# A change to a kernel

A Trainium2 kernel in raw Bass. Each change is traced through the code before it is run; then its result is given, and at the end why.

## The inputs

From the reference program:

~~~python
kernel_name = 'mk_decoder_postln_d1_seqx_r4_c090d8'
~~~

The reference program's inputs, by name, type and shape:

~~~text
x: float32 [4, 512, 512]
ctx_2048: float32 [4, 64, 512]
L0_attn_Wq: float32 [512, 512]
L0_attn_Wk: float32 [512, 512]
L0_attn_Wv: float32 [512, 512]
L0_attn_Wo: float32 [512, 512]
L0_xattn_ln_w: float32 [512]
L0_xattn_ln_b: float32 [512]
L0_xattn_wq: float32 [2048, 512]
L0_xattn_wq_scale: float32 []
L0_xattn_q_in_scale: float32 [512]
L0_xattn_wqx: float32 [2048, 512]
L0_xattn_wqx_scale: float32 []
L0_xattn_qx_in_scale: float32 [512]
L0_xattn_wk: float32 [1024, 512]
L0_xattn_wk_scale: float32 []
L0_xattn_k_in_scale: float32 [512]
L0_xattn_wv: float32 [1024, 512]
L0_xattn_wv_scale: float32 []
L0_xattn_v_in_scale: float32 [512]
L0_xattn_w_kv_x: float32 [2048, 512]
L0_xattn_qln_w: float32 [128]
L0_xattn_qln_b: float32 [128]
L0_xattn_kln_w: float32 [128]
L0_xattn_kln_b: float32 [128]
L0_xattn_qxln_w: float32 [128]
L0_xattn_qxln_b: float32 [128]
L0_xattn_kxln_w: float32 [128]
L0_xattn_kxln_b: float32 [128]
L0_xattn_wproj: float32 [512, 4096]
L0_xattn_proj_w_scale: float32 []
L0_xattn_proj_in_scale: float32 []
L0_xattn_proj_smooth: float32 [4096]
L0_ffn_w_gate_up: float32 [4096, 512]
L0_ffn_w_down: float32 [512, 2048]
~~~

## The kernel

This version passes the check below. Parts that the changes do not touch are left out, as marked.

~~~python
from contextlib import ExitStack
import concourse.bass as bass
from concourse import mybir
F32 = mybir.dt.float32
F16 = mybir.dt.float16
BF16 = mybir.dt.bfloat16
U16 = mybir.dt.uint16
ALU = mybir.AluOpType
ACT = mybir.ActivationFunctionType
AX = mybir.AxisListType
RADD = bass.bass_isa.ReduceOp.add
RMAX = bass.bass_isa.ReduceOp.max
P = 128
NB = 4
S = 512
D = 512
KT = D // P
ST = S // P
NG = 8
SC = 64
F = 2048
FT = F // P
EPS = 1e-5
# ... lines 24 to 26 left out
INT_ROUND = 1.5 * 2.0 ** 23
Q, QX, K, V = range(4)
WPART = ((Q,), (QX,), (K, V))
WCOL = {Q: 0, QX: 256, K: 512, V: 640}
WIDE = {Q: 256, QX: 256, K: P, V: P}
WABS = 1024
NABS1, NABS = 2 * F * D // (P * WABS), 3 * F * D // (P * WABS)
NCH = 12
TURN = {(28, 2): 0, (28, 3): 1, (29, 1): 2, (29, 2): 3, (29, 3): 4, (30, 1): 5, (30, 2): 6, (30, 3): 7,
        (31, 0): 8, (31, 1): 9, (31, 2): 10, (31, 3): 11}
KVPART = ((0,), (1, 2), (3,), ())
class Chain:
    def __init__(self, eng, sem):
        self.eng, self.sem, self.base, self.n = eng, sem, 0, 0
    def do(self, ins):
        ins.then_inc(self.sem, 1)
        self.n += 1
    def sync(self):
        self.eng.wait_ge(self.sem, self.base + self.n)
def build(nc, a, out):
    ctx = ExitStack()
    with ctx:
        def sem(name):
            return ctx.enter_context(nc.semaphore(name))
        def sb(stack, name, shape, dt=F32):
            return stack.enter_context(nc.sbuf_tensor(name, shape, dt))
        bank = [ctx.enter_context(nc.psum_tensor(f"bank{i}", [P, 512], F32)) for i in range(8)]
        S0, S1, T0, T1, OB, P0, P1, MB = bank
        SB_, TB_ = [S0, S1], [T0, T1]
# ... lines 56 to 78 left out
        CPOW = cst[:, 4, 0:7]
# ... lines 80 to 82 left out
        wsc = sb(ctx, "wsc", [P, 2])
        winv = sb(ctx, "winv", [P, 2])
# ... lines 85 to 90 left out
        bnA = sb(ctx, "bnA", [P, ST, 6])
        vE = sb(ctx, "vE", [P, ST])
        rstd = sb(ctx, "rstd", [P, ST])
        yb = sb(ctx, "yb", [P, 2, D], BF16)
        terms = sb(ctx, "terms", [P, 4, D], BF16)
        ymag, yck, ysum = terms[:, 0, :], terms[:, 1:3, :], terms[:, 3, :]
        stageAB = ExitStack()
        XQ = sb(stageAB, "XQ", [P, NB, 4, KT, S], BF16)
        stA = ExitStack()
        Wq, Wk, Wv, Wo = (sb(stA, f"W{c}", [P, KT, D]) for c in "qkvo")
        xT = sb(stA, "xT", [P, 2, KT, S])
        qm = sb(stA, "qm", [P, ST, D])
        kA = sb(stA, "kA", [P, ST, D])
# ... lines 104 to 111 left out
        wst = sb(stB, "wst", [P, 2, KT, 256])
        wqs = sb(stB, "wqs", [P, 2, 2, KT, 512], F16)
# ... lines 114 to 121 left out
        KV = sb(stB, "KV", [P, 2, ST, 256])
        kn = sb(stB, "kn", [P, ST, P])
        kxr = sb(stB, "kxr", [P, P])
        VB = sb(stB, "VB", [P, 4, 256])
# ... lines 126 to 139 left out
        wa = sb(stB, "wa", [P, WABS])
# ... lines 141 to 143 left out
        wgu = sb(stC, "wgu", [P, KT, 2 * F], BF16)
        wdn = sb(stC, "wdn", [P, FT, D], BF16)
# ... lines 146 to 165 left out
        names = """small_loaded x_loaded w_loadedq w_loadedk w_loadedv w_loadedo ctx_loaded
# ... lines 167 to 171 left out
            maxA_ready pA_scaled yA_added varA_ready rstdA_ready xn_ready xq_ready
            scores_made proj_q_made proj_kv_made kvx_made av_made pt_made qt_made kt_made kxt_made
            xs_made pxt_made out_made
            max_ready exp_done raw_out kv_out kvx_out qt_out kt_out kxt_out ob_out pt_out pxt_out xexp_done
            bn_ready stats_ready nq_ready pr_scaled xs_sub px_scaled cq_ready acc_done
            wh_ready wl_ready wp_ready vx_cleared vx_copied
            abs_loaded abs_made abs_ready absum_ready tern_scaled tern_int tern_made
            xi_added xi_made xit_made xit_out gu_made silu_done h_made hr_added hb_ready ht_made ht_out dn_made y_ready
            varX_ready varY_ready rstdX_ready rstdY_ready xn_done yo_ready""".split()
        s = {n: sem(n) for n in names}
        chunk_loaded = [sem(f"chunk_loaded{i}") for i in range(2)]
        out_stored = [sem(f"out_stored{i}") for i in range(2)]
        wst_loaded = [sem(f"wst_loaded{i}") for i in range(2)]
        xt_loaded = [sem(f"xt_loaded{i}") for i in range(2)]
        block = ctx.enter_context(nc.Block())
        TT = NB * NG
        def tern(c):
            if c < 8:
                return wgu[:, c // 2, (c % 2) * F:(c % 2 + 1) * F]
            return wdn[:, (c - 8) * 4:(c - 7) * 4, :].rearrange("p k n -> p (k n)")
        def stage(c):
            if c % 2 == 0:
                return wst[:, :, :, :].rearrange("p s k n -> p (s k n)")
            return wqs[:, 0, :, :, :].rearrange("p a k n -> p (a k n)").bitcast(F32)
        def split_weights(g, c, k):
            if c in (K, V):
                lo = WCOL[c] - WCOL[K]
                return whk[:, k, lo:lo + P], wlk[:, k, lo:lo + P]
            lo = WCOL[c]
            return wqs[:, g % 2, 0, k, lo:lo + 256], wqs[:, g % 2, 1, k, lo:lo + 256]
        def staged(part, c, k):
            lo = WCOL[c] - WCOL[WPART[part % 3][0]]
            return wst[:, part % 2, k, lo:lo + WIDE[c]]
        def ktile(ap):
            return ap.rearrange("(k p) n -> p k n", p=P)
        @block.sync
        def _(sp):
            def load_xT(b, slot):
                sp.dma_start(xT[:, slot], a["xT"][b].rearrange("(k p) n -> p k n", p=P)).then_inc(xt_loaded[slot], 16)
            load_xT(0, 0)
            sp.dma_start(Wq[:], ktile(a["Wq"])).then_inc(s["w_loadedq"], 16)
            sp.dma_start(Wk[:], ktile(a["Wk"])).then_inc(s["w_loadedk"], 16)
            sp.dma_start(Wv[:], ktile(a["Wv"])).then_inc(s["w_loadedv"], 16)
            for dst, name in ((lnc[:], "lnc"), (insc[:], "insc"), (hln[:], "hln"), (scal[:], "scal"), (smT[:].rearrange("p g c -> p (g c)"), "smooth")):
                sp.dma_start(dst, a[name]).then_inc(s["small_loaded"], 16)
            sp.dma_start(Wo[:], ktile(a["Wo"])).then_inc(s["w_loadedo"], 16)
            for b in range(NB):
                sp.dma_start(x1[:, b * ST:(b + 1) * ST], a["x"][b].rearrange("(t p) n -> p t n", p=P)).then_inc(s["x_loaded"], 16)
# ... lines 220 to 223 left out
            sp.wait_ge(s["yA_made"], ST * NB)
            sp.dma_start(cT[:], ktile(a["ctxT"])).then_inc(s["ctx_loaded"], 16)
            def load_proj(part):
                if part >= 2:
                    sp.wait_ge(s["wl_ready"], 2 * (part - 1))
                lo = WCOL[WPART[part % 3][0]]
                sp.dma_start(wst[:, part % 2], ktile(a["wcat"][part // 3])[:, :, lo:lo + 256]).then_inc(wst_loaded[part % 2], 16)
            def load_context(g):
                if g:
                    sp.wait_ge(s["kvx_made"], 2 * g)
                sp.dma_start(wkx[:], a["wkvx"][g].rearrange("(k p) n -> p k n", p=P)).then_inc(s["wkx_loaded"], 16)
            def load_out(g):
                if g:
                    sp.wait_ge(s["wp_ready"], g)
                sp.dma_start(wpst[:], a["wproj"][g].rearrange("(k p) n -> p k n", p=P)).then_inc(s["wpst_loaded"], 16)
            def copy_vx(u):
                even, odd = (2 * u) % 4, (2 * u + 1) % 4
                sp.wait_ge(s["kvx_out"], u + 1)
                sp.dma_start(VB[SC:P, even, P:2 * P], VB[0:SC, even, 0:P]).then_inc(s["vx_copied"], 16)
                sp.dma_start(VB[0:SC, odd, 0:P], VB[SC:P, odd, P:2 * P]).then_inc(s["vx_copied"], 16)
            abs1 = a["wgu"].rearrange("(n r) (c w) -> n (r c) w", n=NABS1, w=WABS)
            abs2 = a["wdn"].rearrange("(n q r) w -> n q (r w)", n=NABS - NABS1, q=P)
            def load_abs(n):
                if n:
                    sp.wait_ge(s["abs_made"], n)
                sp.dma_start(wa[:], abs1[n] if n < NABS1 else abs2[n - NABS1]).then_inc(s["abs_loaded"], 16)
            def load_chunk(c):
                if c < 2:
                    sp.wait_ge(s["wl_ready"], 6 * NG)
                    sp.wait_ge(s["proj_q_made"], 4 * (TT - 4))
                else:
                    sp.wait_ge(s["tern_int"], c - 1)
                dst = stage(c)
                if c < 8:
                    src = ktile(a["wgu"])[:, c // 2, (c % 2) * F:(c % 2 + 1) * F]
                else:
                    src = ktile(a["wdn"])[:, (c - 8) * 4:(c - 7) * 4, :]
                    dst = dst.rearrange("p (k n) -> p k n", k=4)
                sp.dma_start(dst, src).then_inc(chunk_loaded[c % 2], 16)
            load_proj(0)
            load_proj(1)
            load_context(0)
            load_proj(2)
            load_out(0)
            copy_vx(0)
# ... lines 269 to 272 left out
            for n in range(TT):
                g, b = n // NB, n % NB
                if b % 2 and n + 1 < TT:
                    copy_vx((n + 1) // 2)
                if b == 0 and g + 1 < NG:
                    load_out(g + 1)
                if b == 1 and g + 1 < NG:
                    load_context(g + 1)
                if n + 1 < NABS:
                    load_abs(n + 1)
                if n == TT - 5:
                    load_chunk(0)
                    load_chunk(1)
                for st in range(ST):
                    if (n, st) in TURN and TURN[n, st] + 2 < NCH:
                        load_chunk(TURN[n, st] + 2)
                if b < 3 and 3 * (g + 1) + b + 2 < 3 * NG:
                    load_proj(3 * (g + 1) + b + 2)
            ov = out.rearrange("b (t p) n -> (b t) p n", p=P)
            sp.wait_ge(s["yo_ready"], 1)
            sp.dma_start(ov[0], yo[:, 0]).then_inc(out_stored[0], 16)
            sp.wait_ge(s["yo_ready"], 2)
# ... lines 295 to 302 left out
        def _(pe):
            mm = nc.tensor.matmul
            def product(dst, lhs, rhs, n=KT):
                for k in range(n):
                    ins = mm(dst, lhs(k), rhs(k), start=(k == 0), stop=(k == n - 1))
                return ins
            def turn_xn(b):
                for k in range(KT):
                    if k == 0:
                        pe.wait_ge(s["xn_ready"], ST * b + ST)
                        pe.wait_ge(s["mA_out"], KT * b + KT)
                    for t in range(ST):
                        ins = nc.tensor.transpose(bank[4 + k][:, t * P:(t + 1) * P], xn[:, t, k * P:(k + 1) * P], identf[:])
                    ins.then_inc(s["xA_turned"], 1)
# ... lines 317 to 352 left out
            turn_xn(NB - 1)
            def project(dst, c, n, j):
                b = n % NB
                for k in range(KT):
                    for m, w in enumerate(split_weights(n // NB, c, k)):
                        ins = mm(dst, XQ[:, b, c, k, j * P:(j + 1) * P], w,
                                 start=(k == 0 and m == 0), stop=(k == KT - 1 and m == 1))
                return ins
            def proj_q(n, j):
                for i, c in enumerate((Q, QX)):
                    if n % NB == 0 and j == 0:
                        pe.wait_ge(s["wl_ready"], 6 * (n // NB) + 2 * (i + 1))
                    ins = project(P0[:, 256 * i:256 * i + 256], c, n, j)
                ins.then_inc(s["proj_q_made"], 1)
# ... lines 367 to 379 left out
            def kvx(u):
                for k in range(KT):
                    ins = mm(P1[:, 0:256], cT[:, k, (u % 2) * P:(u % 2 + 1) * P], wkx[:, k, :], start=(k == 0), stop=(k == KT - 1))
                ins.then_inc(s["kvx_made"], 1)
            def turn_q(n, j):
                pe.wait_ge(s["nq_ready"], 4 * n + j + 1)
                for h in range(4):
                    ins = nc.tensor.transpose(MB[:, h * P:(h + 1) * P], nq[:, j % 2, h * P:(h + 1) * P], identf[:])
                ins.then_inc(s["qt_made"], 1)
            def turn_k(n):
                pe.wait_ge(s["nq_ready"], 4 * n + 3)
                for t in range(ST):
                    ins = nc.tensor.transpose(MB[:, t * P:(t + 1) * P], kn[:, t, :], identf[:])
                ins.then_inc(s["kt_made"], 1)
            def turn_kx(n):
                pe.wait_ge(s["ident_set"], 2)
                pe.wait_ge(s["nq_ready"], 4 * n + 1)
                pe.wait_ge(s["kv_out"], 3 * n + 3)
                nc.tensor.transpose(P1[:, 256:256 + P], kxn[:, :], identf[:]).then_inc(s["kxt_made"], 1)
# ... lines 399 to 412 left out
            def turn_x(t, par):
                pe.wait_ge(s["xi_made"], t + 1)
                if par or not (isinstance(t, int) and t == 0):
                    pe.wait_ge(s["xit_out"], t)
                for k in range(KT):
                    ins = nc.tensor.transpose(MBh[:, k * P:(k + 1) * P], xib[:, k * P:(k + 1) * P], identb[:])
                ins.then_inc(s["xit_made"], 1)
            def project_out(T):
                pe.wait_ge(s["cq_ready"], T + 1)
                for c in range(4):
                    ins = mm(P0[:, :], cq[:, T % 2, c * P:(c + 1) * P], wp[:, c, :], start=(c == 0), stop=(c == 3))
                ins.then_inc(s["out_made"], 1)
# ... lines 425 to 443 left out
            def pair(g, b, first, last):
                n = 4 * g + b
                nxt = not (last and b == 3)
                for st in range(ST):
                    T = 4 * n + st
# ... lines 449 to 464 left out
                    def next_proj():
                        if T >= 3:
                            pe.wait_ge(s["acc_done"], T - 2)
                        if st < 3:
                            proj_kv(n + 1, st)
                        pe.wait_ge(s["raw_out"], 4 * n + 4 + st)
                        proj_q(n + 1, st)
# ... lines 472 to 504 left out
                    if st and T >= 2:
                        if b == 0 and st == 2:
                            pe.wait_ge(s["wp_ready"], g + 1)
                        if T >= 3:
                            pe.wait_ge(s["acc_done"], T - 2)
                        pe.wait_ge(s["raw_out"], 4 * n + 4 + (st + 1 if nxt else 0))
                        project_out(T - 2)
                    if st == 3 and nxt:
# ... lines 513 to 544 left out
            LT = 4 * TT
            def gate_up(t, par, j, first):
                if j == 0:
                    pe.wait_ge(s["xit_out"], t + 1)
                for half in range(2):
                    dst = bank[(2 * j + half) % 4]
                    if j >= 2 or not first:
                        if half == 0:
                            pe.wait_ge(s["silu_done"], 4 * t + (j - 1))
                        else:
                            pe.wait_ge(s["h_made"], 4 * t + (j - 1))
                    col = half * F + j * D
                    for k in range(KT):
                        ins = mm(dst[:], xiT[:, t % 3, k, :], wgu[:, k, col:col + D], start=(k == 0), stop=(k == KT - 1))
                    ins.then_inc(s["gu_made"], 1)
            def turn_h(t, u):
                pe.wait_ge(s["hb_ready"], 4 * t + 2 * u + 2)
                if t:
                    pe.wait_ge(s["ht_out"], 2 * t + (u - 1))
                half = bank[4 + u][:, :].bitcast(BF16)
                for c in range(8):
                    ins = nc.tensor.transpose(half[:, c * P:(c + 1) * P], hb[:, (8 * u + c) * P:(8 * u + c + 1) * P], identb[:])
                ins.then_inc(s["ht_made"], 1)
            def down(t):
                if t:
                    pe.wait_ge(s["y_ready"], t)
                for c in range(FT):
                    if c % 8 == 0:
                        pe.wait_ge(s["ht_out"], 2 * t + c // 8 + 1)
                    ins = mm(bank[6][:], hT[:, c, :], wdn[:, c, :], start=(c == 0), stop=(c == FT - 1))
                ins.then_inc(s["dn_made"], 1)
            NT = NB * ST
            av(LT - 1)
            pe.wait_ge(s["acc_done"], LT - 2)
            project_out(LT - 2)
            turn_x(1, 1)
            pe.wait_ge(s["tern_made"], 8)
            gate_up(0, 0, 0, True)
            gate_up(0, 0, 1, True)
            pe.wait_ge(s["acc_done"], LT - 1)
            project_out(LT - 1)
            gate_up(0, 0, 2, True)
            gate_up(0, 0, 3, True)
            pe.wait_ge(s["tern_made"], 12)
            pe.wait_ge(s["acc_done"], LT)
            pe.wait_ge(s["ob_out"], LT)
            for t in range(NT):
                for j in range(4):
                    if t + 1 < NT:
                        gate_up(t + 1, (t + 1) % 2, j, False)
# ... lines 595 to 600 left out
        def _(act):
            act_f = nc.scalar.activation
            def copy(dst, src):
                return act_f(dst, src, ACT.Copy)
            def x_out(b):
                for k in range(KT):
                    act.wait_ge(s["xA_turned"], KT * b + k + 1)
                    for c in range(4):
                        act_f(XQ[:, b, c, k, :], bank[4 + k][:], ACT.Identity, bias=rowsc[:, 1, c, k:k + 1],
                              scale=rowsc[:, 0, c, k:k + 1]).then_inc(s["xA_out"], 1)
            act.wait_ge(s["rowsc_ready"], 8)
            act.wait_ge(s["small_loaded"], 16 * 5)
            for b in range(NB):
# ... lines 614 to 621 left out
                for e in range(KT):
                    act.wait_ge(s["maxA_ready"], KT * b + e + 1)
                    act_f(pA[:, e, :], bank[4 + e][:], ACT.Exp, bias=mxA[:, e:e + 1], scale=0.25, accum_out=suA[:, e:e + 1]).then_inc(s["pA_exp"], 1)
                for f in range(KT):
                    act.wait_ge(s["vA_made"], KT * b + f + 1)
# ... lines 627 to 631 left out
            def split_high(part, ks):
                act.wait_ge(wst_loaded[part % 2], 16 * (part // 2) + 16)
                for c in WPART[part % 3]:
                    for k in ks:
                        ins = act_f(split_weights(part // 3, c, k)[0], staged(part, c, k), ACT.Copy, scale=srel[:, c, k:k + 1])
                ins.then_inc(s["wh_ready"], 1)
            def rows_proj(g):
                act.wait_ge(s["wpst_loaded"], 16 * g + 16)
                for c in range(4):
                    ins = copy(wp[:, c, :], wpst[:, c, :])
                ins.then_inc(s["wp_ready"], 1)
            def raw_kv(n, j, par):
                act.wait_ge(s["proj_q_made"], 4 * n + j + 1)
                if not (isinstance(n, int) and 4 * n + j == 0):
                    act.wait_ge(s["nq_ready"], 4 * n + j)
                copy(raw[:, :], P0[:, :]).then_inc(s["raw_out"], 1)
                kv_copy(n, j, par)
            def kv_copy(n, part, par):
                if KVPART[part]:
                    act.wait_ge(s["proj_kv_made"], 3 * n + part + 1)
                    lo, hi = KVPART[part][0], KVPART[part][-1] + 1
                    copy(KV[:, par, lo:hi, :].rearrange("p t c -> p (t c)"), P1[:, 0:256 * (hi - lo)]).then_inc(s["kv_out"], 1)
            def kvx_out(u):
                act.wait_ge(s["kvx_made"], u + 1)
                copy(kxr[:, :], P1[:, 0:P])
                for half in range(2):
                    lo = half * SC
                    ins = copy(VB[lo:lo + SC, (2 * u + half) % 4, half * P:(half + 1) * P], P1[lo:lo + SC, P:2 * P])
                ins.then_inc(s["kvx_out"], 1)
            def qt_out(n, j):
                act.wait_ge(s["qt_made"], 4 * n + j + 1)
                for c in range(2):
                    ins = act_f(qT[:, 2 * c:2 * c + 2, j * P:(j + 1) * P], MB[:, c * 256:(c + 1) * 256].rearrange("p (h s) -> p h s", h=2),
                                ACT.Identity, scale=hlq[:, 2 * c:2 * c + 1], bias=hlq[:, 2 * c + 1:2 * c + 2])
                ins.then_inc(s["qt_out"], 1)
            def kt_out(n):
                act.wait_ge(s["kt_made"], n + 1)
                act_f(kT[:, :], MB[:, :], ACT.Identity, scale=hln[:, 2:3], bias=hln[:, 3:4]).then_inc(s["kt_out"], 1)
            def kxt_out(u):
                act.wait_ge(s["kxt_made"], u + 1)
                act_f(kxT[:, :], P1[:, 256:256 + P], ACT.Identity, scale=hln[:, 6:7], bias=hln[:, 7:8]).then_inc(s["kxt_out"], 1)
            act.wait_ge(s["yA_made"], ST * NB)
            act.wait_ge(s["hlq_ready"], 1)
# ... lines 675 to 685 left out
            kxt_out(0)
            act.wait_ge(s["gain_ready"], 1)
            rows_proj(0)
            def sum_abs(n):
                act.wait_ge(s["abs_loaded"], 16 * n + 16)
                act_f(wa[:], wa[:], ACT.Abs, accum_out=asum[:, n:n + 1]).then_inc(s["abs_made"], 1)
            def tern_out(c):
                if c % 4 == 0:
                    act.wait_ge(s["proj_q_made"], 4 * (TT - 3 + c // 4))
                    act.wait_ge(s["proj_kv_made"], 3 * (TT - 3 + c // 4))
                act.wait_ge(s["tern_scaled"], c + 1)
                act_f(tern(c), stage(c), ACT.Copy, bias=-INT_ROUND).then_inc(s["tern_int"], 1)
            def xt_out(t, par):
                act.wait_ge(s["xit_made"], t + 1)
                copy(xiT[:, t % 3, :, :], MBh[:, 0:512].rearrange("p (c s) -> p c s", c=4)).then_inc(s["xit_out"], 1)
            def xi_out(t, par):
                act.wait_ge(s["xi_added"], t + 1)
                if t:
                    act.wait_ge(s["xit_made"], t)
                act_f(xib[:], xi[:], ACT.Copy, bias=-INT_ROUND).then_inc(s["xi_made"], 1)
            def x_norm(t):
                act.wait_ge(s["rstdX_ready"], t + 1)
                act_f(x1[:, t, :], x1[:, t, :], ACT.Identity, scale=rsC[:, 0:1], bias=nbC[:, 0:1]).then_inc(s["xn_done"], 1)
            def ob_out(T):
                act.wait_ge(s["av_made"], T + 1)
                if T >= 2:
                    act.wait_ge(s["cq_ready"], T - 1)
                for c in range(4):
                    ins = act_f(yb[:, T % 2, c * P:(c + 1) * P], OB[:, c * P:(c + 1) * P], ACT.Copy, scale=rsT[:, T // 16, c:c + 1])
                ins.then_inc(s["ob_out"], 1)
            def pair(g, b, first, last):
                n = 4 * g + b
                nxt = not (last and b == 3)
                for st in range(ST):
                    T = 4 * n + st
                    for h in range(2):
                        act.wait_ge(s["max_ready"], 2 * T + h + 1)
                        if T:
                            act.wait_ge(s["pt_made"], 2 * T + (h - 1))
                        act_f(pr[:, h, :], SB_[h][:], ACT.Exp, bias=nmx[:, st, h:h + 1], accum_out=su[:, st, h:h + 1]).then_inc(s["exp_done"], 1)
                    if st == 1:
                        act.wait_ge(s["pxt_made"], n + 1)
                        copy(pxT[:, :, :].rearrange("p t s -> p (t s)"), T0[:, :]).then_inc(s["pxt_out"], 1)
                    if nxt and st in (1, 3):
                        raw_kv(n + 1, st, (b + 1) % 2)
                    if T:
                        ob_out(T - 1)
                    if nxt and st == 3:
                        kt_out(n + 1)
                    if nxt and st == 2:
                        raw_kv(n + 1, st, (b + 1) % 2)
                    for h in range(2):
                        act.wait_ge(s["pt_made"], 2 * T + h + 1)
                        if h == 0 and T >= 2:
                            act.wait_ge(s["av_made"], T - 1)
                        copy(prT[:, st % 2, :, h, :], TB_[h][:].rearrange("p (t s) -> p t s", t=ST)).then_inc(s["pt_out"], 1)
                        if h == 0 and st == 0:
                            qt_out(n, 3)
                        if h == 0 and st in (1, 2) and nxt:
                            qt_out(n + 1, st - 1)
                        if h == 1 and st == 3 and nxt:
                            qt_out(n + 1, 2)
                    if st == 2:
                        if nxt and b % 2:
                            kxt_out((n + 1) // 2)
                        if n < NABS:
                            sum_abs(n)
                    if b == 0 and st == 1 and not first:
                        act.wait_ge(s["out_made"], T - 1)
                        rows_proj(g)
                    if n == TT - 1 and st == 2:
                        xi_out(0, 0)
                    if n == TT - 1 and st == 3:
                        xt_out(0, 0)
                        xi_out(1, 1)
                    if n == TT - 1 and st:
                        x_norm(st - 1)
                    if (n, st) in TURN:
                        tern_out(TURN[n, st])
                    if b < 3 and not last and st in (2, 3):
                        split_high(3 * (g + 1) + b, (0, 1) if st == 2 else (2, 3))
                    if st == 0:
                        if nxt and b % 2:
                            kvx_out((n + 1) // 2)
                        act.wait_ge(s["xs_sub"], n + 1)
                        act_f(px[:, :, :, :], px[:, :, :, :], ACT.Exp).then_inc(s["xexp_done"], 1)
                        if nxt:
                            raw_kv(n + 1, 0, (b + 1) % 2)
# ... lines 774 to 780 left out
            LT = 4 * TT
            ob_out(LT - 1)
            NT = NB * ST
            def silu(t, par, j, first=False):
                act.wait_ge(s["gu_made"], 8 * t + 2 * j + 1)
                if not (first and j < 2):
                    act.wait_ge(s["h_made"], 4 * t + (j - 1))
                act_f(hs[:, j % 2, :], bank[(2 * j) % 4][:], ACT.Silu, scale=am2[:, t % 4, 0:1]).then_inc(s["silu_done"], 1)
            def hb_out(t, j, first):
                act.wait_ge(s["hr_added"], 4 * t + j + 1)
                if j == 0 and not first:
                    act.wait_ge(s["ht_made"], 2 * t)
                act_f(hb[:, j * D:(j + 1) * D], hi_[:, j * D:(j + 1) * D], ACT.Copy, bias=-INT_ROUND).then_inc(s["hb_ready"], 1)
            def h_out(t, u):
                act.wait_ge(s["ht_made"], 2 * t + u + 1)
                if u == 0 and t:
                    act.wait_ge(s["dn_made"], t)
                copy(hT[:, 8 * u:8 * u + 8, :], bank[4 + u][:, :].bitcast(BF16).rearrange("p (c s) -> p c s", c=8)).then_inc(s["ht_out"], 1)
            def y_norm(t, par):
                act.wait_ge(s["rstdY_ready"], t + 1)
                if t >= 2:
                    act.wait_ge(out_stored[par], 16 * (t // 2))
                act_f(yo[:, par], y[:, par], ACT.Identity, scale=rsC[:, 1:2], bias=nbC[:, 1:2]).then_inc(s["yo_ready"], 1)
            xt_out(1, 1)
            xi_out(2, 0)
# ... lines 806 to 826 left out
        def _(dve):
# ... lines 828 to 836 left out
            own.do(v.tensor_scalar(hlq[:, 2:4], hln[:, 4:6], float(P) ** -0.5, None, ALU.mult))
            v.tensor_reduce(smaxp[:], insc[:], AX.X, ALU.max).then_inc(s["insc_max"], 1)
            dve.wait_ge(s["smax_ready"], 1)
            own.do(v.reciprocal(rsmax[:], smax[:]))
# ... lines 841 to 912 left out
            def split_low(part, half):
                dve.wait_ge(s["wh_ready"], 2 * part + half + 1)
                for c in WPART[part % 3]:
                    for k in (2 * half, 2 * half + 1):
                        wh, wl = split_weights(part // 3, c, k)
                        ins = v.scalar_tensor_tensor(out=wl, in0=staged(part, c, k), scalar=srel[:, c, k:k + 1],
                                                     in1=wh, op0=ALU.mult, op1=ALU.subtract)
                ins.then_inc(s["wl_ready"], 1)
            def head_stats(n, j, par):
                dve.wait_ge(s["raw_out"], 4 * n + j + 1)
                for h in range(4):
                    v.bn_stats(bnB[:, h, :], raw[:, h * P:(h + 1) * P])
                slots = list(range(4))
                for i, t in enumerate(KVPART[j]):
                    if i == 0:
                        dve.wait_ge(s["kv_out"], 3 * n + j + 1)
                    v.bn_stats(bnB[:, 4 + i, :], KV[:, par, t, 0:P])
                    slots.append(4 + i)
                if j == 0 and n % 2 == 0:
                    dve.wait_ge(s["kvx_out"], n // 2 + 1)
                    v.bn_stats(bnB[:, 6, :], kxr[:, :])
                    slots.append(6)
                own.do(v.memset(pad[:], 0.0))
                own.sync()
                for h in slots:
                    ins = v.bn_aggr(mvB[:, h, :], bnB[:, h, :])
                ins.then_inc(s["bn_ready"], 1)
            def head_norm(n, j, par):
                dve.wait_ge(s["stats_ready"], 4 * n + j + 1)
                if j == 0 and n % 2 == 0:
                    v.tensor_scalar(kxn[:, :], kxr[:, :], mvB[:, 6, 0:1], rdev[:, 6:7], ALU.subtract, ALU.mult)
                for i, t in enumerate(KVPART[j]):
                    v.tensor_scalar(kn[:, t, :], KV[:, par, t, 0:P], mvB[:, 4 + i, 0:1], rdev[:, 4 + i:5 + i], ALU.subtract, ALU.mult)
                for h in range(4):
                    ins = v.tensor_scalar(nq[:, j % 2, h * P:(h + 1) * P], raw[:, h * P:(h + 1) * P], mvB[:, h, 0:1], rdev[:, h:h + 1],
                                          ALU.subtract, ALU.mult)
                ins.then_inc(s["nq_ready"], 1)
            def scale_rows(T, st):
                for h in range(2):
                    dve.wait_ge(s["exp_done"], 2 * T + h + 1)
                    own.do(v.reciprocal(ri[:, h:h + 1], su[:, st, h:h + 1]))
                    own.sync()
                    v.tensor_scalar(pr[:, h, :], pr[:, h, :], ri[:, h:h + 1], None, ALU.mult).then_inc(s["pr_scaled"], 1)
            def round_terms(T):
                par = T % 2
                dve.wait_ge(s["ob_out"], T + 1)
                own.do(v.tensor_scalar(yb[:, par], yb[:, par], FP8_MAX, -FP8_MAX, ALU.min, ALU.max))
                own.sync()
                own.do(v.tensor_scalar(ymag.bitcast(U16), yb[:, par].bitcast(U16), 0x7F80, None, ALU.bitwise_and))
                own.sync()
                own.do(v.tensor_scalar(yck[:, par], ymag, FP8_TINY, FP8_ROUND, ALU.max, ALU.mult))
                own.sync()
                own.do(v.tensor_tensor(ysum, yb[:, par], yck[:, par], ALU.add))
                own.sync()
                if T >= 2:
                    dve.wait_ge(s["out_made"], T - 1)
                v.tensor_tensor(cq[:, par, :], ysum, yck[:, par], ALU.subtract).then_inc(s["cq_ready"], 1)
            def accumulate(T, slot):
                dve.wait_ge(s["out_made"], T + 1)
                v.scalar_tensor_tensor(out=x1[:, slot, :], in0=P0[:, :], scalar=pscale[:, 0:1], in1=x1[:, slot, :],
                                       op0=ALU.mult, op1=ALU.add).then_inc(s["acc_done"], 1)
            dve.wait_ge(s["yA_made"], ST * NB)
            dve.wait_ge(s["wh_ready"], 1)
# ... lines 976 to 985 left out
            NT = NB * ST
            def stats(src, slot, done):
                own.do(v.bn_stats(bnC[:, slot, :], src))
                own.sync()
                v.memset(padC[:], 0.0)
                v.bn_aggr(mvC[:, slot, :], bnC[:, slot, :]).then_inc(done, 1)
            def scales(t, w):
                own.do(v.tensor_scalar(am[:, w, 1:2], am[:, w, 0:1], EPS, 1.0 / 127.0, ALU.max, ALU.mult))
                own.sync()
                own.do(v.reciprocal(am2[:, t % 4, 2 + w:3 + w], am[:, w, 1:2]))
                own.do(v.tensor_scalar(am2[:, t % 4, w:w + 1], am[:, w, 1:2], wsc[:, w:w + 1], None, ALU.mult))
                own.sync()
            def x_stats(t):
                stats(x1[:, t, :], 0, s["varX_ready"])
            def x_prepare(t, par):
                dve.wait_ge(s["xn_done"], t + 1)
                own.do(v.tensor_reduce(am[:, 0, 0:1], x1[:, t, :], AX.X, ALU.max, apply_absolute_value=True))
                own.sync()
                scales(t, 0)
                if par or not (isinstance(t, int) and t == 0):
                    dve.wait_ge(s["xi_made"], t)
                v.tensor_scalar(xi[:], x1[:, t, :], am2[:, t % 4, 2:3], INT_ROUND, ALU.mult, ALU.add).then_inc(s["xi_added"], 1)
            def tern_scale(c):
                w = 0 if c < 8 else 1
                dve.wait_ge(chunk_loaded[c % 2], 16 * (c // 2 + 1))
                v.tensor_scalar(stage(c), stage(c), winv[:, w:w + 1], INT_ROUND, ALU.mult, ALU.add).then_inc(s["tern_scaled"], 1)
            def tern_clip(c):
                dve.wait_ge(s["tern_int"], c + 1)
                v.tensor_scalar(tern(c), tern(c), 1.0, -1.0, ALU.min, ALU.max).then_inc(s["tern_made"], 1)
            def sums_ready():
                dve.wait_ge(s["abs_made"], NABS)
                v.tensor_reduce(asum2[:, 0:1], asum[:, 0:NABS1], AX.X, ALU.add)
                v.tensor_reduce(asum2[:, 1:2], asum[:, NABS1:NABS], AX.X, ALU.add).then_inc(s["abs_ready"], 1)
            def means_ready():
                dve.wait_ge(s["absum_ready"], 1)
                own.do(v.tensor_scalar(wsc[:, 0:1], asum3[:, 0:1], 1.0 / (2 * F * D), EPS, ALU.mult, ALU.max))
                own.do(v.tensor_scalar(wsc[:, 1:2], asum3[:, 1:2], 1.0 / (F * D), EPS, ALU.mult, ALU.max))
                own.sync()
                own.do(v.reciprocal(winv[:], wsc[:]))
                own.sync()
            def pair(g, b, first, last):
                n = 4 * g + b
                nxt = not (last and b == 3)
                for st in range(ST):
                    T = 4 * n + st
                    if T >= 3 and st != 1:
                        accumulate(T - 3, (4 * b + st - 3) % 16)
                    for h in range(2):
                        dve.wait_ge(s["scores_made"], 2 * T + h + 1)
                        v.tensor_reduce(nmx[:, st, h:h + 1], SB_[h][:], AX.X, ALU.max, negate=True).then_inc(s["max_ready"], 1)
                    if st == 0:
                        head_norm(n, 3, b % 2)
                    elif nxt:
                        head_norm(n + 1, st - 1, (b + 1) % 2)
                    scale_rows(T, st)
                    if nxt and st in (1, 3):
                        head_stats(n + 1, st, (b + 1) % 2)
                    if T:
                        round_terms(T - 1)
                    if nxt and st == 2:
                        head_stats(n + 1, st, (b + 1) % 2)
                    if n == NABS and st == 1:
                        sums_ready()
                    if n == NABS + 1 and st == 1:
                        means_ready()
                    if (n, st) in TURN:
                        c = TURN[n, st]
                        if c:
                            tern_clip(c - 1)
                        tern_scale(c)
                    if n == TT - 1 and st:
                        x_prepare(st - 1, (st - 1) % 2)
                    if n == TT - 1:
                        x_stats(st)
                    if b < 3 and not last and st == 3:
                        split_low(3 * (g + 1) + b, 0)
                    if st == 0:
                        if T >= 2:
                            accumulate(T - 2, (4 * b - 2) % 16)
                        if b and not last:
                            split_low(3 * (g + 1) + b - 1, 1)
                        dve.wait_ge(s["xs_made"], n + 1)
                        xs = MB[:, :].rearrange("p (t h s) -> p t h s", h=2, t=ST)
                        own.do(v.tensor_reduce(xmx[:, :, :], xs, AX.X, ALU.max))
                        own.sync()
                        v.tensor_tensor(px[:].rearrange("p t h s -> p (t h) s"), MB[:, :].rearrange("p (u s) -> p u s", s=SC),
                                        xmx[:].rearrange("p t h -> p (t h)").unsqueeze(2).to_broadcast([P, 2 * ST, SC]),
                                        ALU.subtract).then_inc(s["xs_sub"], 1)
                        dve.wait_ge(s["xexp_done"], n + 1)
                        own.do(v.tensor_reduce(su[:, :, 2:4], px[:, :, :, :], AX.X, ALU.add))
                        own.sync()
                        own.do(v.reciprocal(rix[:], su[:, :, 2:4]))
                        own.sync()
                        v.tensor_tensor(px[:].rearrange("p t h s -> p (t h) s"), px[:].rearrange("p t h s -> p (t h) s"),
                                        rix[:].rearrange("p t h -> p (t h)").unsqueeze(2).to_broadcast([P, 2 * ST, SC]),
                                        ALU.mult).then_inc(s["px_scaled"], 1)
                        if nxt:
                            head_stats(n + 1, 0, (b + 1) % 2)
# ... lines 1084 to 1088 left out
            for b in range(NB):
                pair(NG - 1, b, False, True)
            LT = 4 * TT
            accumulate(LT - 3, 13)
            round_terms(LT - 1)
            accumulate(LT - 2, 14)
            tern_clip(11)
            def h_make(t, par, j):
                dve.wait_ge(s["gu_made"], 8 * t + 2 * j + 2)
                dve.wait_ge(s["silu_done"], 4 * t + j + 1)
                v.scalar_tensor_tensor(out=hh[:, par, j * D:(j + 1) * D], in0=bank[(2 * j + 1) % 4][:], scalar=am2[:, t % 4, 0:1],
                                       in1=hs[:, j % 2, :], op0=ALU.mult, op1=ALU.mult).then_inc(s["h_made"], 1)
            def h_scales(t, par):
                dve.wait_ge(s["h_made"], 4 * t + 4)
                own.do(v.tensor_reduce(am[:, 1, 0:1], hh[:, par, :], AX.X, ALU.max, apply_absolute_value=True))
                own.sync()
                scales(t, 1)
            def h_round(t, par, j, first):
                if not first:
                    dve.wait_ge(s["hb_ready"], 4 * t + (j - 3))
                v.tensor_scalar(hi_[:, j * D:(j + 1) * D], hh[:, par, j * D:(j + 1) * D], am2[:, t % 4, 3:4], INT_ROUND,
                                ALU.mult, ALU.add).then_inc(s["hr_added"], 1)
            def y_make(t, par):
                dve.wait_ge(s["dn_made"], t + 1)
                if t >= 2:
                    dve.wait_ge(s["yo_ready"], t - 1)
                v.scalar_tensor_tensor(out=y[:, par], in0=bank[6][:], scalar=am2[:, t % 4, 1:2], in1=x1[:, t, :],
                                       op0=ALU.mult, op1=ALU.add).then_inc(s["y_ready"], 1)
                dve.wait_ge(s["y_ready"], t + 1)
                if t:
                    dve.wait_ge(s["rstdY_ready"], t)
                stats(y[:, par], 1, s["varY_ready"])
# ... lines 1121 to 1141 left out
        def _(pool):
# ... lines 1143 to 1160 left out
            def deviations(tile):
                pool.wait_ge(s["bn_ready"], tile + 1)
                own.do(g.tensor_tensor(gvar[:], mvB[:, :, 1], geps[:], ALU.add))
                own.sync()
                g.tensor_tensor(rdev[:], gvar[:], CPOW, ALU.pow).then_inc(s["stats_ready"], 1)
            def pair(gr, b, first, last):
                n = 4 * gr + b
                nxt = not (last and b == 3)
                for st in range(ST):
                    T = 4 * n + st
                    if nxt:
                        deviations(4 * n + 4 + st)
                    if n == NABS and st == 1:
                        pool.wait_ge(s["abs_ready"], 1)
                        g.partition_all_reduce(asum3[:], asum2[:], P, RADD).then_inc(s["absum_ready"], 1)
            pool.wait_ge(s["yA_made"], ST * NB)
            g.memset(VB[:], 0.0).then_inc(s["vx_cleared"], 1)
            for j in range(4):
                deviations(j)
# ... lines 1180 to 1196 left out
            def of_x(t):
                deviation(0, s["varX_ready"], t + 1, s["xn_done"], s["rstdX_ready"])
            def of_y(t):
                deviation(1, s["varY_ready"], t + 1, s["yo_ready"], s["rstdY_ready"])
            NT = NB * ST
# ... lines 1202 to 1211 left out
    def cols(x):
        return np.ascontiguousarray(np.asarray(x).reshape(KT, P).T)
# ... lines 1214 to 1218 left out
    def of(x, g, n):
        return x[g * n:(g + 1) * n]
# ... lines 1221 to 1238 left out
def kernel(**inputs):
# ... lines 1240 to 1244 left out
    aps = {k[3:]: nc.dram_tensor(k, v.shape, mybir.dt.from_np(v.dtype), kind="ExternalInput").ap() for k, v in arrays.items()}
    out = nc.dram_tensor("out_rows", (NB, S, D), F32, kind="ExternalOutput").ap()
# ... lines 1247 to 1250 left out
~~~

## The check

Each version is built for the chip and then run in the instruction-level simulator with its race detector on. The run must end, and the outputs must be finite and agree with the reference within bounds. A version can fail by a data race, a semaphore race, a deadlock, NaN or inf, wrong values, a read of memory that it has not written, or a refusal by the build. The simulator fills memory that was never written with NaN and refuses most reads of bytes that still belong to an earlier tile.

## Change 1, to the kernel above

~~~diff
--- before.py
+++ after.py
@@ -31,9 +31,8 @@
 WIDE = {Q: 256, QX: 256, K: P, V: P}
 WABS = 1024
 NABS1, NABS = 2 * F * D // (P * WABS), 3 * F * D // (P * WABS)
-NCH = 12
-TURN = {(28, 2): 0, (28, 3): 1, (29, 1): 2, (29, 2): 3, (29, 3): 4, (30, 1): 5, (30, 2): 6, (30, 3): 7,
-        (31, 0): 8, (31, 1): 9, (31, 2): 10, (31, 3): 11}
+SUMS = {4 * (i // 3) + i % 3 + 1: i for i in range(NABS)}
+TURN = {4 * n + st: i for i, (n, st) in enumerate((n, st) for n in range(10, 28) for st in ((1, 3) if n < 16 else (1,)))}
 KVPART = ((0,), (1, 2), (3,), ())
 class Chain:
     def __init__(self, eng, sem):
@@ -94,6 +93,8 @@
         yb = sb(ctx, "yb", [P, 2, D], BF16)
         terms = sb(ctx, "terms", [P, 4, D], BF16)
         ymag, yck, ysum = terms[:, 0, :], terms[:, 1:3, :], terms[:, 3, :]
+        scr_gu = nc.dram_tensor("tern_gu", (P, KT, 2 * F), BF16, kind="Internal").ap()
+        scr_dn = nc.dram_tensor("tern_dn", (P, FT, D), BF16, kind="Internal").ap()
         stageAB = ExitStack()
         XQ = sb(stageAB, "XQ", [P, NB, 4, KT, S], BF16)
         stA = ExitStack()
@@ -175,24 +176,17 @@
             max_ready exp_done raw_out kv_out kvx_out qt_out kt_out kxt_out ob_out pt_out pxt_out xexp_done
             bn_ready stats_ready nq_ready pr_scaled xs_sub px_scaled cq_ready acc_done
             wh_ready wl_ready wp_ready vx_cleared vx_copied
-            abs_loaded abs_made abs_ready absum_ready tern_scaled tern_int tern_made
+            abs_loaded abs_made abs_ready winv_ready absum_ready tern_read tern_scaled tern_int tern_made tern_stored
             xi_added xi_made xit_made xit_out gu_made silu_done h_made hr_added hb_ready ht_made ht_out dn_made y_ready
             varX_ready varY_ready rstdX_ready rstdY_ready xn_done yo_ready""".split()
         s = {n: sem(n) for n in names}
-        chunk_loaded = [sem(f"chunk_loaded{i}") for i in range(2)]
+        tern_loaded = [sem(f"tern_loaded{i}") for i in range(3)]
         out_stored = [sem(f"out_stored{i}") for i in range(2)]
         wst_loaded = [sem(f"wst_loaded{i}") for i in range(2)]
         xt_loaded = [sem(f"xt_loaded{i}") for i in range(2)]
         block = ctx.enter_context(nc.Block())
         TT = NB * NG
-        def tern(c):
-            if c < 8:
-                return wgu[:, c // 2, (c % 2) * F:(c % 2 + 1) * F]
-            return wdn[:, (c - 8) * 4:(c - 7) * 4, :].rearrange("p k n -> p (k n)")
-        def stage(c):
-            if c % 2 == 0:
-                return wst[:, :, :, :].rearrange("p s k n -> p (s k n)")
-            return wqs[:, 0, :, :, :].rearrange("p a k n -> p (a k n)").bitcast(F32)
+        wt = wa[:, 0:WABS // 2].bitcast(BF16)
         def split_weights(g, c, k):
             if c in (K, V):
                 lo = WCOL[c] - WCOL[K]
@@ -247,19 +241,32 @@
                 if n:
                     sp.wait_ge(s["abs_made"], n)
                 sp.dma_start(wa[:], abs1[n] if n < NABS1 else abs2[n - NABS1]).then_inc(s["abs_loaded"], 16)
-            def load_chunk(c):
-                if c < 2:
-                    sp.wait_ge(s["wl_ready"], 6 * NG)
-                    sp.wait_ge(s["proj_q_made"], 4 * (TT - 4))
+            gu_cols = ktile(a["wgu"])
+            dn_cols = ktile(a["wdn"])
+            def piece(gu, dn, i):
+                if i < NABS1:
+                    return gu[:, i // 4, (i % 4) * WABS:(i % 4 + 1) * WABS]
+                return dn[:, 2 * (i - NABS1):2 * (i - NABS1) + 2, :]
+            def load_tern(i):
+                if i:
+                    sp.wait_ge(s["tern_stored"], 16 * i)
                 else:
-                    sp.wait_ge(s["tern_int"], c - 1)
-                dst = stage(c)
-                if c < 8:
-                    src = ktile(a["wgu"])[:, c // 2, (c % 2) * F:(c % 2 + 1) * F]
+                    sp.wait_ge(s["abs_made"], NABS)
+                dst = wa[:] if i < NABS1 else wa[:].rearrange("p (k n) -> p k n", k=2)
+                sp.dma_start(dst, piece(gu_cols, dn_cols, i)).then_inc(s["tern_read"], 16)
+            def store_tern(i):
+                sp.wait_ge(s["tern_made"], i + 1)
+                src = wt[:] if i < NABS1 else wt[:].rearrange("p (k n) -> p k n", k=2)
+                sp.dma_start(piece(scr_gu, scr_dn, i), src).then_inc(s["tern_stored"], 16)
+            def fetch_tern(i):
+                if i == 0:
+                    sp.wait_ge(s["tern_stored"], 16 * NABS)
+                sp.wait_ge(s["proj_q_made"], 4 * (TT - 3 + i))
+                sp.wait_ge(s["proj_kv_made"], 3 * (TT - 3 + i))
+                if i < 2:
+                    sp.dma_start(wgu[:, 2 * i:2 * i + 2, :], scr_gu[:, 2 * i:2 * i + 2, :]).then_inc(tern_loaded[i], 16)
                 else:
-                    src = ktile(a["wdn"])[:, (c - 8) * 4:(c - 7) * 4, :]
-                    dst = dst.rearrange("p (k n) -> p k n", k=4)
-                sp.dma_start(dst, src).then_inc(chunk_loaded[c % 2], 16)
+                    sp.dma_start(wdn[:], scr_dn).then_inc(tern_loaded[i], 16)
             load_proj(0)
             load_proj(1)
             load_context(0)
@@ -278,14 +285,18 @@
                     load_out(g + 1)
                 if b == 1 and g + 1 < NG:
                     load_context(g + 1)
-                if n + 1 < NABS:
-                    load_abs(n + 1)
-                if n == TT - 5:
-                    load_chunk(0)
-                    load_chunk(1)
-                for st in range(ST):
-                    if (n, st) in TURN and TURN[n, st] + 2 < NCH:
-                        load_chunk(TURN[n, st] + 2)
+                if TT - 4 <= n < TT - 1:
+                    fetch_tern(n - (TT - 4))
+                for T in range(4 * n, 4 * n + 4):
+                    if T in SUMS:
+                        if SUMS[T] + 1 < NABS:
+                            load_abs(SUMS[T] + 1)
+                        else:
+                            load_tern(0)
+                    if T in TURN:
+                        store_tern(TURN[T])
+                        if TURN[T] + 1 < NABS:
+                            load_tern(TURN[T] + 1)
                 if b < 3 and 3 * (g + 1) + b + 2 < 3 * NG:
                     load_proj(3 * (g + 1) + b + 2)
             ov = out.rearrange("b (t p) n -> (b t) p n", p=P)
@@ -578,14 +589,15 @@
             pe.wait_ge(s["acc_done"], LT - 2)
             project_out(LT - 2)
             turn_x(1, 1)
-            pe.wait_ge(s["tern_made"], 8)
+            pe.wait_ge(tern_loaded[0], 16)
+            pe.wait_ge(tern_loaded[1], 16)
             gate_up(0, 0, 0, True)
             gate_up(0, 0, 1, True)
             pe.wait_ge(s["acc_done"], LT - 1)
             project_out(LT - 1)
             gate_up(0, 0, 2, True)
             gate_up(0, 0, 3, True)
-            pe.wait_ge(s["tern_made"], 12)
+            pe.wait_ge(tern_loaded[2], 16)
             pe.wait_ge(s["acc_done"], LT)
             pe.wait_ge(s["ob_out"], LT)
             for t in range(NT):
@@ -689,12 +701,15 @@
             def sum_abs(n):
                 act.wait_ge(s["abs_loaded"], 16 * n + 16)
                 act_f(wa[:], wa[:], ACT.Abs, accum_out=asum[:, n:n + 1]).then_inc(s["abs_made"], 1)
-            def tern_out(c):
-                if c % 4 == 0:
-                    act.wait_ge(s["proj_q_made"], 4 * (TT - 3 + c // 4))
-                    act.wait_ge(s["proj_kv_made"], 3 * (TT - 3 + c // 4))
-                act.wait_ge(s["tern_scaled"], c + 1)
-                act_f(tern(c), stage(c), ACT.Copy, bias=-INT_ROUND).then_inc(s["tern_int"], 1)
+            def tern_scale(i):
+                w = 0 if i < NABS1 else 1
+                if i == 0:
+                    act.wait_ge(s["winv_ready"], 1)
+                act.wait_ge(s["tern_read"], 16 * i + 16)
+                act_f(wa[:], wa[:], ACT.Copy, scale=winv[:, w:w + 1], bias=INT_ROUND).then_inc(s["tern_scaled"], 1)
+            def tern_round(i):
+                act.wait_ge(s["tern_scaled"], i + 1)
+                act_f(wt[:], wa[:], ACT.Copy, bias=-INT_ROUND).then_inc(s["tern_int"], 1)
             def xt_out(t, par):
                 act.wait_ge(s["xit_made"], t + 1)
                 copy(xiT[:, t % 3, :, :], MBh[:, 0:512].rearrange("p (c s) -> p c s", c=4)).then_inc(s["xit_out"], 1)
@@ -748,8 +763,11 @@
                     if st == 2:
                         if nxt and b % 2:
                             kxt_out((n + 1) // 2)
-                        if n < NABS:
-                            sum_abs(n)
+                    if T in SUMS:
+                        sum_abs(SUMS[T])
+                    if T in TURN:
+                        tern_scale(TURN[T])
+                        tern_round(TURN[T])
                     if b == 0 and st == 1 and not first:
                         act.wait_ge(s["out_made"], T - 1)
                         rows_proj(g)
@@ -760,8 +778,6 @@
                         xi_out(1, 1)
                     if n == TT - 1 and st:
                         x_norm(st - 1)
-                    if (n, st) in TURN:
-                        tern_out(TURN[n, st])
                     if b < 3 and not last and st in (2, 3):
                         split_high(3 * (g + 1) + b, (0, 1) if st == 2 else (2, 3))
                     if st == 0:
@@ -1005,13 +1021,9 @@
                 if par or not (isinstance(t, int) and t == 0):
                     dve.wait_ge(s["xi_made"], t)
                 v.tensor_scalar(xi[:], x1[:, t, :], am2[:, t % 4, 2:3], INT_ROUND, ALU.mult, ALU.add).then_inc(s["xi_added"], 1)
-            def tern_scale(c):
-                w = 0 if c < 8 else 1
-                dve.wait_ge(chunk_loaded[c % 2], 16 * (c // 2 + 1))
-                v.tensor_scalar(stage(c), stage(c), winv[:, w:w + 1], INT_ROUND, ALU.mult, ALU.add).then_inc(s["tern_scaled"], 1)
-            def tern_clip(c):
-                dve.wait_ge(s["tern_int"], c + 1)
-                v.tensor_scalar(tern(c), tern(c), 1.0, -1.0, ALU.min, ALU.max).then_inc(s["tern_made"], 1)
+            def tern_clip(i):
+                dve.wait_ge(s["tern_int"], i + 1)
+                v.tensor_scalar(wt[:], wt[:], 1.0, -1.0, ALU.min, ALU.max).then_inc(s["tern_made"], 1)
             def sums_ready():
                 dve.wait_ge(s["abs_made"], NABS)
                 v.tensor_reduce(asum2[:, 0:1], asum[:, 0:NABS1], AX.X, ALU.add)
@@ -1021,8 +1033,7 @@
                 own.do(v.tensor_scalar(wsc[:, 0:1], asum3[:, 0:1], 1.0 / (2 * F * D), EPS, ALU.mult, ALU.max))
                 own.do(v.tensor_scalar(wsc[:, 1:2], asum3[:, 1:2], 1.0 / (F * D), EPS, ALU.mult, ALU.max))
                 own.sync()
-                own.do(v.reciprocal(winv[:], wsc[:]))
-                own.sync()
+                v.reciprocal(winv[:], wsc[:]).then_inc(s["winv_ready"], 1)
             def pair(g, b, first, last):
                 n = 4 * g + b
                 nxt = not (last and b == 3)
@@ -1044,15 +1055,12 @@
                         round_terms(T - 1)
                     if nxt and st == 2:
                         head_stats(n + 1, st, (b + 1) % 2)
-                    if n == NABS and st == 1:
+                    if n == 8 and st == 1:
                         sums_ready()
-                    if n == NABS + 1 and st == 1:
+                    if n == 9 and st == 1:
                         means_ready()
-                    if (n, st) in TURN:
-                        c = TURN[n, st]
-                        if c:
-                            tern_clip(c - 1)
-                        tern_scale(c)
+                    if T - 1 in TURN:
+                        tern_clip(TURN[T - 1])
                     if n == TT - 1 and st:
                         x_prepare(st - 1, (st - 1) % 2)
                     if n == TT - 1:
@@ -1092,7 +1100,6 @@
             accumulate(LT - 3, 13)
             round_terms(LT - 1)
             accumulate(LT - 2, 14)
-            tern_clip(11)
             def h_make(t, par, j):
                 dve.wait_ge(s["gu_made"], 8 * t + 2 * j + 2)
                 dve.wait_ge(s["silu_done"], 4 * t + j + 1)
@@ -1170,7 +1177,7 @@
                     T = 4 * n + st
                     if nxt:
                         deviations(4 * n + 4 + st)
-                    if n == NABS and st == 1:
+                    if n == 8 and st == 1:
                         pool.wait_ge(s["abs_ready"], 1)
                         g.partition_all_reduce(asum3[:], asum2[:], P, RADD).then_inc(s["absum_ready"], 1)
             pool.wait_ge(s["yA_made"], ST * NB)
~~~

### Trace

1. The hunks in order.
 - Constants: SUMS and a new TURN, keyed by T; NCH goes.
 - Two DRAM scratch tensors: `scr_gu` (128,4,4096) and `scr_dn` (128,16,512), BF16.
 - Semaphores: `winv_ready`, `tern_read`, `tern_stored` and three `tern_loaded` are added, two `chunk_loaded` go. `wt` is a BF16 view of `wa[:, 0:512]`.
 - SP: `load_tern`, `store_tern` and `fetch_tern` replace `load_chunk`, and the loop body changes.
 - PE: waits on `tern_loaded` replace those on `tern_made`.
 - ACT: `tern_scale` and `tern_round` on `wa`/`wt`, with `sum_abs` driven by SUMS.
 - DVE: `tern_clip` on `wt`; `winv` signals `winv_ready`; sums move to n=8, means to n=9; `tern_clip(11)` goes.
 - Pool: all-reduce at n=8.

2. Tables. NABS1 = 2*2048*512/131072 = 16 and NABS = 24. SUMS keys are 1,2,3,5,6,7,...,29,30,31, with i=23 at T=31. TURN takes st 1 and 3 for n=10..15 (12 entries, T=41,43,...,63) and st 1 for n=16..27 (12 entries, T=65,69,...,109). That makes 24 pieces, i=23 at T=109. DVE clips at T=42,...,110, all inside the loop, so the removed tail clip leaves no gap. T must be a plain integer; the old `n == NABS` and `n < NABS` already needed that in the middle groups.

3. Shapes. For i<16, `gu[:, i//4, (i%4)*1024 : +1024]`: i=0 gives k=0, columns 0:1024; i=15 gives k=3, 3072:4096. For i=16 it is dn blocks 0:2, for i=23 blocks 14:16. `wa` is [128,1024], or [128,2,512] rearranged, and `wt` is 512*4/2 = 1024 BF16, the same forms. The scratch is filled completely, in the layout of `wgu` and `wdn`, so the fetch reads only written bytes. `w = 0 if i < NABS1` picks the matching scale.

4. Can two uses of `wa` overlap? `load_abs(n)` waits for `abs_made` n. `load_tern(0)` waits for `abs_made` 24, after the last `sum_abs` at T=31. Then: load i gives `tern_read` 16i+16; ACT scale gives `tern_scaled` i+1; ACT round waits for that and gives `tern_int`; DVE clip gives `tern_made`; store waits for i+1; load i+1 waits for `tern_stored` 16(i+1). Middle trip i=12: read 208, made 13, stored 208, next load waits for 208. One load and one store at most are in flight, so no wait can be met by a mixed count. Each same-engine read after write on ACT has a semaphore wait. The cycle is closed.

5. Does `tern_round` destroy its own input? Output element k lies at byte 2k, input element k at byte 4k. The write position never passes the read position of an ascending stream. The two-port split hazard that the Trainium skill describes on the VectorE page belongs to DVE modes; ACT has one read and one write port according to its SBUF page. The DVE clip is in place at identical addresses. Element 0 writes bytes 0-1 after its own read; element 1023 writes 2046-2047, bytes read long before. Closed on the stream order.

6. Arithmetic. `ACT.Copy` with a pointer scale is used in `split_high`, with an immediate bias in the old `tern_out`; ACTIVATE computes func(scale*in+bias), so both together are legal. The FP32 result near 1.5*2^23 is the rounded integer, and subtracting it gives a small integer exact in BF16; the clip then gives -1, 0 or 1. One rounding instead of two moves only near-ties.

7. `winv`. DVE at T=37 (n=9) writes it with `winv_ready`, after `own.sync()` on `wsc`. ACT at T=41 waits for 1. `asum` is complete at T=31; DVE waits for `abs_made` 24 at n=8. Pool's `deviations(37)` needs `bn_ready` from `head_stats(9,1)`, which DVE issues before `sums_ready`; then `abs_ready` arrives. DVE needs `absum_ready` only at n=9. No loop.

8. Can SP block something needed? In loop n with T=4n+3 in TURN, `store_tern` waits for the clip in DVE's T=4n+4. Before that clip DVE needs scores, `head_norm` and `ob_out(T-1)`. Among the SP items behind it are `load_tern` of the next piece; where b < 3, `load_proj` of part 3(g+1)+b+2, used two or more pairs later (b=0: in b=2), and already held by `wl_ready` until `split_low(...,1)` in pair n+1, which comes after the clip; and, where n+1 is odd, `copy_vx` of loop n+1, needed for pair n+2. None feeds the awaited clip.

9. Does `load_out` lock with ACT? At n=16 SP waits for `wp_ready` 5, which `rows_proj(4)` gives at ACT T=65 after `tern_scale(12)`. That needs `load_tern(12)`, issued in loop 15 after the clip at DVE T=64. It was issued before `load_out`, so ACT proceeds. `load_context` waits for a kvx of the current pair, independent of the pending clip. For T=41 then 43, the clip at DVE T=42 lets load 1 go before ACT T=43. In the SUMS phase, n=4: piece 12 is loaded at loop 3, T=15; `load_out(2)` waits for `rows_proj(1)` at ACT T=17, after `sum_abs(12)`, which has its data. No cycle. The first load of `wa` lies in left-out lines 269-272, untouched.

10. Fetches over `XQ`. The old `tern_out(c)` waited for `proj_q_made` 4*(29+c//4) and `proj_kv_made` 3*(29+c//4) before writing four chunks. `fetch_tern(0)` waits for 116 and 87, then writes `wgu[:, 0:2]`, 16384 bytes per partition, the size of `XQ[:, 0]`. Fetch 1 waits for 120/90, fetch 2 for 124/93. The regions equal those of chunks 0-3, 4-7 and 8-11. The exact offsets are in left-out lines, but the guards cover the same bytes; the PE counts also follow its reads of ACT's stage A data.
 Fetch 0 also waits for `tern_stored` 384; the final store is issued in loop 27. DRAM reads therefore follow completion, as the DMA page asks. Fetches 1 and 2 come later on SP. At n=28, 29 and 30 the awaited projections belong to pairs 27, 28 and 29, so SP does not starve `copy_vx(15)`.

11. Removed waits. PE now waits for `tern_loaded[0]` and `[1]` before `gate_up` and for `[2]` before `down`, each a dedicated semaphore reaching 16. Could late buffers over `wst`/`wqs` or the fourth part of `XQ` have relied on `tern_int`? DVE's `head_norm(31,3)` at T=124 follows `raw_out` 128, hence `proj_q_made` 128, before `x_prepare` at T=125. `hs` and `hh` follow `gu_made`. The old staging accesses themselves are gone. `wa` is last used by the store for T=109, well before the FFN.

12. Space and limits. SBUF does not grow; four more semaphores are added to roughly a hundred visible ones, below the 256 on the core, of which some are reserved. DMA and ACT touch no illegal memory.

13. No fault was found. The riskiest new access is the repeated reuse of `wa`/`wt`, above all `load_tern(i+1)` over bytes being stored; `sp.wait_ge(s["tern_stored"], 16 * i)` closes it. The `XQ` overlay is closed by the `proj_q_made`/`proj_kv_made` waits. Remaining doubt rests on the overlapping narrow ACT write and on left-out layout lines. The forecast is a pass.

Verdict before the run: it passes the check (chance of passing: 88 in 100).

### Result

The version passed the check.

## Why change 1 passed

A near version deadlocked:

~~~text
DeadlockException: Deadlock detected!
simulate(): machine quiescent with 27 timeline(s) still parked — deadlock:
  core 0 I-14404: parked on SemWait { wait: SyncWait { sync_type: semaphore, id: 180, ant_name: Some("tern_read"), wait_mode: sem_ge_imm, wait_value: Some(80), wait_reg: None }, receive_overhead_ns: 8 }
  core 0 I-197: parked on SemWait { wait: SyncWait { sync_type: semaphore, id: 172, ant_name: Some("wp_ready"), wait_mode: sem_ge_imm, wait_value: Some(4), wait_reg: None }, receive_overhead_ns: 0 }
[cut]
~~~

From that version to this one:

~~~diff
--- before.py
+++ after.py
@@ -294,8 +294,8 @@
                         else:
                             load_tern(0)
-                    if T - 1 in TURN:
-                        store_tern(TURN[T - 1])
-                        if TURN[T - 1] + 1 < NABS:
-                            load_tern(TURN[T - 1] + 1)
+                    if T in TURN:
+                        store_tern(TURN[T])
+                        if TURN[T] + 1 < NABS:
+                            load_tern(TURN[T] + 1)
                 if b < 3 and 3 * (g + 1) + b + 2 < 3 * NG:
                     load_proj(3 * (g + 1) + b + 2)
~~~

The easiest place to break is the order of waits on two in-order queues, SP and ACT, at a group start. At n=12, g=3, b=0, SP first runs `load_out(4)`, whose `sp.wait_ge(s["wp_ready"], g)` wants 4. That fourth increment comes from `rows_proj(3)` on ACT at T=49, and ACT reaches it only after `tern_scale(4)`, because `TURN[49]` is 4. `tern_scale(4)` waits for `tern_read` 80, given by `load_tern(4)`.

In this version `if T in TURN:` handles T=47 in SP loop 11: `store_tern(3)` and then `load_tern(4)` are issued before loop 12 reaches `load_out(4)`. The store's own wait is met by the clip of piece 3, which DVE does at T=48, ahead of ACT's T=49 work.

The near version tested `T - 1 in TURN`, so T=47 was handled at T=48, inside loop 12 and behind `load_out(4)`. SP waited for ACT and ACT waited for SP. The message fits both ends: I-14404 on `tern_read` 80 and I-197 on `wp_ready` 4. The message does not name engines. Among the printed calls `tern_read` 80 fits only `tern_scale(4)`; `wp_ready` 4 fits `load_out(4)` and also PE's `pe.wait_ge(s["wp_ready"], g + 1)` at T=50, which needs the same increment from `rows_proj(3)`. The rule comes from the code: a wait must not stand on a queue ahead of the work that its producer needs first.

The trace in hindsight. The forecast was right. Step 9 decided it: it asked whether `load_out` locks with ACT and closed it because `load_tern(12)` is issued in loop 15, before the `load_out` of n=16. Its values hold: `wp_ready` 5, T=65, piece 12. The same argument covers n=12, where the near version stopped, though the trace did not run that boundary by hand. Steps 10 and 11 rested partly on left-out layout lines, as step 10 said. The pass settles their doubt about the overlay, and step 5's about the overlapping narrow ACT write, for the simulator only; a run on the chip was not run.

To carry over. When a store and reload chain is added to an in-order DMA queue, check at each group boundary that the reload is issued before any queue wait whose producer sits behind the reload's consumer. A shift of one turn can move it across that wait.
